# A change to a kernel

A Trainium2 kernel in Tile. Each change is traced through the code before it is run; then its result is given, and at the end why.

## The inputs

From the reference program:

~~~python
kernel_name = 'mk_seq_postln_d1_jaxref_r4_43dfb8'
~~~

The reference program's inputs, by name, type and shape:

~~~text
L0_attn_x: float32 [8, 1024, 256]
L0_attn_Wq: float32 [256, 1024]
L0_attn_bq: float32 [1024]
L0_attn_Wk: float32 [256, 1024]
L0_attn_bk: float32 [1024]
L0_attn_Wv: float32 [256, 1024]
L0_attn_bv: float32 [1024]
L0_attn_Wo: float32 [1024, 256]
L0_attn_bo: float32 [256]
L0_ffn_in_proj_w: float32 [768, 256]
L0_ffn_in_proj_b: float32 [768]
L0_ffn_out_proj_w: float32 [256, 256]
L0_ffn_out_proj_b: float32 [256]
L0_ffn_ln1_g: float32 [256]
L0_ffn_ln1_b: float32 [256]
L0_ffn_ln2_g: float32 [256]
L0_ffn_ln2_b: float32 [256]
L0_ffn_wg: float32 [256, 8]
L0_ffn_w1: float32 [8, 256, 1024]
L0_ffn_b1: float32 [8, 1024]
L0_ffn_w2: float32 [8, 1024, 256]
L0_ffn_b2: float32 [8, 256]
~~~

## The kernel

This version passes the check below. Parts that the changes do not touch are left out, as marked.

~~~python
from contextlib import ExitStack
import concourse.bass as bass
import concourse.tile as tile
from concourse import mybir
from concourse.masks import make_identity, make_upper_triangular
from concourse._compat import with_exitstack
FP = mybir.dt.float32
BF = mybir.dt.bfloat16
I32 = mybir.dt.int32
ET = mybir.EngineType
AF = mybir.ActivationFunctionType
ALU = mybir.AluOpType
AX = mybir.AxisListType
PSUM = bass.MemoryType.PSUM
P = 128
D = 256
DC = D // P
H1, C1 = 16, 64
HID = H1 * C1
L, N = 8, 1024
NT = L * N // P
NJ = N // P
E, FF = 8, 1024
FC = FF // P
CAP = L * N // E
RW = 2 * D + 1
EARLY = 2
EPS = 1e-5
MASKED = 1e30
@with_exitstack
def fused_kernel(ctx: ExitStack, tc: tile.TileContext, a: dict, out: bass.AP):
    nc = tc.nc
    const = ctx.enter_context(tc.tile_pool(name="const", bufs=1))
    small = ctx.enter_context(tc.tile_pool(name="small", bufs=4))
    ident = const.tile([P, P], FP, name="ident")
    make_identity(nc, ident)
    mhalf = const.tile([P, 1], FP, name="mhalf")
    nc.gpsimd.memset(mhalf, -0.5)
    dram = ctx.enter_context(tc.tile_pool(name="dram", bufs=1, space=bass.MemoryType.DRAM))
    x1_d = dram.tile([L * N, D], FP, name="x1_d")
    rows_d = dram.tile([L * N, RW], FP, name="rows_d")
    def norm_scalars(r):
        st = small.tile([P, 6], FP, name="st")
        nc.vector.bn_stats(out=st, in_=r)
        mv = small.tile([P, 2], FP, name="mv")
        nc.vector.bn_aggr(out=mv, in_=st)
        ve = small.tile([P, 1], FP, name="ve")
        nc.gpsimd.tensor_scalar(ve, mv[:, 1:2], EPS, None, ALU.add)
        rs = small.tile([P, 1], FP, name="rs")
        nc.gpsimd.tensor_tensor(rs, ve, mhalf, ALU.pow)
        return mv[:, 0:1], rs
    phase_a(tc, a, ident, x1_d, norm_scalars)
    late = ctx.enter_context(tc.tile_pool(name="late", bufs=1))
    keep = {
        "w12": late.tile([P, DC, E, D], FP, name="w12"),
        "acc": late.tile([P, E, D], FP, name="acc"),
        "hot": late.tile([P, E, NT], FP, name="hot"),
        "gain": late.tile([P, D], FP, name="gain"),
        "red": late.tile([P, NT], FP, name="red"),
    }
    constants(nc, late, keep)
    nc.scalar.dma_start(keep["gain"], a["ln2_g"].partition_broadcast(P))
    phase_b(tc, a, ident, x1_d, rows_d, keep, norm_scalars)
    phase_c(tc, a, ident, rows_d, keep, out)
def constants(nc, late, keep):
    def new(name, shape):
        keep[name] = late.tile(shape, FP, name=name)
        return keep[name]
    def count(name, shape, pattern, base, step):
        nc.gpsimd.iota(
            new(name, shape), pattern=pattern, base=base, channel_multiplier=step, allow_small_or_imprecise_dtypes=True
        )
    nc.gpsimd.memset(new("ones", [P, P]), 1.0)
    make_upper_triangular(nc, new("before", [P, P]), val=1.0, diag=False)
    rank = new("rank", [P, E])
# ... lines 76 to 81 left out
    count("place", [P, NT], [[P, NT]], 0, 1)
    count("column", [P, P], [[1, P]], 0, 0)
    nc.gpsimd.memset(new("quarter", [P, 1]), 0.25 * EPS)
def phase_a(tc, a, ident, x1_d, norm_scalars):
    nc = tc.nc
    G = 4
    NR = 4
    with (
        tc.tile_pool(name="aw", bufs=1) as wp,
        tc.tile_pool(name="ax", bufs=2) as xp,
        tc.tile_pool(name="ae", bufs=8) as ep,
        tc.tile_pool(name="aone", bufs=1) as op,
        tc.tile_pool(name="apair", bufs=3, space=PSUM) as pq,
        tc.tile_pool(name="aps", bufs=1, space=PSUM) as pps,
        tc.manual_schedule(),
    ):
        xT_d = a["xT"].rearrange("(c p) t -> p c t", p=P)
        x_d = a["x"].rearrange("(t p) d -> p t d", p=P)
        xT_of = {}
        def load(t):
            xT = xp.tile([P, DC, P], FP, name="xT")
            nc.sync.dma_start(xT, xT_d[:, :, t * P : (t + 1) * P])
            xT_of[t] = xT
        load(0)
        w, bias = {}, {}
        for n in ("k", "q", "v"):
            w[n] = wp.tile([P, DC, HID], FP, name=f"w{n}")
            nc.sync.dma_start(w[n], a[f"W{n}"].rearrange("(c p) f -> p c f", p=P))
        for n in ("k", "q"):
            bias[n] = wp.tile([P, HID], FP, name=f"b{n}")
            nc.scalar.dma_start(bias[n], a[f"b{n}"].partition_broadcast(P))
        nc.vector.tensor_scalar(bias["q"], bias["q"], C1**-0.5, None, ALU.mult)
        bv = wp.tile([P, HID // P], FP, name="bv")
        nc.scalar.dma_start(bv, a["bv"].rearrange("(c p) -> p c", p=P), allow_slow_non_contiguous=True)
        wo = wp.tile([P, HID // P, D], FP, name="wo")
        nc.sync.dma_start(wo, a["Wo"].rearrange("(c p) d -> p c d", p=P))
        bo = wp.tile([P, D], FP, name="bo")
        nc.scalar.dma_start(bo, a["bo"].partition_broadcast(P))
        sel = wp.tile([P, 4, 32], BF, name="sel")
        late = wp.tile([P, 32], BF, name="late")
        tri = ep.tile([P, 2, 512], FP, name="e")[:, 0, 0:P]
# ... lines 123 to 130 left out
        HH = HID // 2
        lim = {}
        for n, big in (("hi", 3e38), ("lo", -3e38)):
            lim[n] = wp.tile([P, HH], FP, name=f"lim_{n}")
            nc.vector.memset(lim[n], big)
            nc.vector.memset(lim[n].rearrange("p (h c) -> p h c", c=C1)[:, :, 0:1], -big)
        odd = wp.tile([P, 1], FP, name="odd")
        nc.vector.tensor_reduce(odd, ident.rearrange("p (t s) -> p s t", s=2)[:, 1, :], AX.X, ALU.add)
        minus = wp.tile([P, 4], FP, name="minus")
# ... lines 140 to 144 left out
        for i in range(2):
            Ls.append(wp.tile([P, 16, 4, 32], FP, name=f"L{i}"))
            R = wp.tile([P, 4, 8, C1], FP, name=f"R{i}")
            nc.gpsimd.memset(R, 0.0)
            Rs.append(R)
            V = wp.tile([P, 2, H1, 4, 32], FP, name=f"V{i}")
# ... lines 151 to 154 left out
        def preset(i):
            nc.vector.tensor_copy(Ls[i], minus[:, None, :, None].to_broadcast([P, 16, 4, 32]))
        preset(0)
        event = wp.tile([1, 1], FP, name="event")
        wait = mybir.DependencyInfo(mybir.DependencyClass.Sync, mybir.DependencyReason.DATA)
        nd = wp.tile([P, 2, HID], FP, name="nd")
        state = {}
        def proj_k(t, half):
            if half == 0:
                state["k", t] = xp.tile([P, HID], FP, name="k")
            k = state["k", t]
            cols = slice(half * 512, half * 512 + 512)
            ps = pps.tile([P, 512], FP, name="ps")
            for c in range(DC):
                nc.tensor.matmul(ps, xT_of[t][:, c, :], w["k"][:, c, cols], start=c == 0, stop=c == DC - 1)
            nc.vector.tensor_tensor(k[:, cols], ps, bias["k"][:, cols], ALU.add)
        def proj_v(t, half):
            if half == 0:
                state["vT", t] = op.tile([P, HID // P, P], FP, name="vT")
            vT = state["vT", t]
            ps = pps.tile([P, 512], FP, name="ps")
# ... lines 176 to 191 left out
        def spread_v(t, ww, part):
            src = state["vT", t].rearrange("p i (w u a b) -> p i w u a b", w=2, u=4, a=4)
            V = Vs[ww].rearrange("p j (i r) u (a b) -> p j i r u a b", r=2, a=4)
            for qd in (2 * part, 2 * part + 1):
                for aa in range(4):
                    nc.vector.tensor_copy(
                        V[32 * aa : 32 * aa + 32, qd % 2, :, qd // 2, :, aa, 0:4],
                        src[32 * qd : 32 * qd + 32, :, ww, :, aa, :],
                    )
        def proj_q(t, half):
            if half == 0:
                state["qm", t] = xp.tile([P, 2, HID], FP, name="qm")
            qm = state["qm", t]
            cols = slice(half * 512, half * 512 + 512)
            ps = pps.tile([P, 512], FP, name="ps")
            for c in range(DC):
                nc.tensor.matmul(ps, xT_of[t][:, c, :], w["q"][:, c, cols], start=c == 0, stop=c == DC - 1)
            nc.vector.scalar_tensor_tensor(
                qm[:, 0, cols], ps, C1**-0.5, bias["q"][:, cols], ALU.mult, ALU.add
            )
        def extrema(t, half):
            k = state["k", t]
            cols = slice(half * HH, half * HH + HH)
            hi = op.tile([P, HH], FP, name="hi")
            nc.vector.tensor_tensor_scan(hi, lim["hi"], k[:, cols], 0.0, ALU.min, ALU.max)
            lo = op.tile([P, HH], FP, name="lo")
            nc.vector.tensor_tensor_scan(lo, lim["lo"], k[:, cols], 0.0, ALU.max, ALU.min)
            state["hilo", t, half] = hi, lo
        def maxima(t, half):
            qm = state["qm", t]
            hi, lo = state["hilo", t, half]
            cols = slice(half * HH, half * HH + HH)
            nc.vector.tensor_tensor(hi, hi, qm[:, 0, cols], ALU.mult)
            nc.vector.tensor_tensor(lo, lo, qm[:, 0, cols], ALU.mult)
            nc.vector.tensor_tensor(qm[:, 1, cols], hi, lo, ALU.max)
        def build(t, r):
# ... lines 228 to 230 left out
            R = Rs[r % 2].rearrange("(x b s) c h i -> x b s c (h i)", b=4, s=2)
# ... lines 232 to 246 left out
        def gather(r):
            one = nc.gpsimd.memset(event, 0.0)
            for _, dma in state["moved"]:
                tc.add_manual_dep(one.ins, dma.ins.name, wait, reason="operands")
            state["ready", r % 2] = one, state["moved"]
        def scores(t, c, which):
# ... lines 253 to 255 left out
            pair = [pq.tile([P, 2, 512], FP, name="pair") for _ in range(2)]
# ... lines 257 to 271 left out
            for x, h in enumerate(heads):
                for u in range(4):
# ... lines 274 to 283 left out
                    tc.add_manual_dep(one.ins, ready.ins.name, wait, reason="operands")
# ... lines 285 to 288 left out
            for i in range(2):
                e = ep.tile([P, 2, 512], FP, name="e")
# ... lines 291 to 293 left out
        def sums(t, c, which):
            ww = c // 4
            h0 = (c % 4) * G
            ps = pps.tile([P, 512], FP, name="sum")
# ... lines 298 to 319 left out
            if which == 0:
                state["S", t, c] = xp.tile([P, 4, G, C1], FP, name="S")
            S = state["S", t, c]
# ... lines 323 to 334 left out
        def divide(t, part):
            if part == 0:
                state["att", t] = op.tile([P, HID], FP, name="att")
            att = state["att", t]
            cols = slice(part * 256, part * 256 + 256)
            nc.vector.reciprocal(att[:, cols], nd[:, 1, cols])
            nc.vector.tensor_tensor(att[:, cols], att[:, cols], nd[:, 0, cols], ALU.mult)
        def store(t):
            nc.sync.dma_start(x1_d[t * P : (t + 1) * P, :], state["x1o", t])
        def turn(t, half):
            if half == 0:
                state["attT", t] = op.tile([P, HID // P, P], FP, name="attT")
            att, attT = state["att", t], state["attT", t]
            ps = pps.tile([P, 512], FP, name="ps")
            for i in range(4):
                c = 4 * half + i
                nc.tensor.transpose(ps[:, i * P : (i + 1) * P], att[:, c * P : (c + 1) * P], ident)
            nc.scalar.copy(attT[:, 4 * half : 4 * half + 4, :], ps)
        def residual(t):
            xr = xp.tile([P, D], FP, name="xr")
            nc.sync.dma_start(xr, x_d[:, t, :])
            state["xr", t] = xr
        def residual_bias(t):
            xr = state["xr", t]
            nc.vector.tensor_tensor(xr, xr, bo, ALU.add)
        def output(t, half):
            attT = state["attT", t]
            if half == 0:
                state["po", t] = pps.tile([P, 512], FP, name="ps")
            ps = state["po", t]
            for c in range(4 * half, 4 * half + 4):
                nc.tensor.matmul(
                    ps[:, :D], attT[:, c, :], wo[:, c, :], start=c == 0, stop=c == HID // P - 1
                )
            if half == 1:
                r = op.tile([P, D], FP, name="r")
                nc.vector.tensor_tensor(r, ps[:, :D], state["xr", t], ALU.add)
                state["r", t] = r, norm_scalars(r)
        def normal(t):
            r, (mean, rs) = state["r", t]
            o = xp.tile([P, D], FP, name="x1o")
            nc.vector.tensor_scalar(o, r, mean, rs, ALU.subtract, ALU.mult)
            state["x1o", t] = o
# ... lines 378 to 381 left out
        after = {4: ("-", turn, 0), 5: ("-", turn, 1)}
# ... lines 383 to 399 left out
        def side(t, job):
            if job is None:
                return
            which, fn, *args = job
            tt = t + {"+": 1, "": 0, "-": -1, "--": -2}[which]
            if 0 <= tt < NT:
                fn(tt, *args)
# ... lines 407 to 421 left out
        before = None
        for t in range(NT + 1):
            live, more = t < NT, t + 1 < NT
            for c in range(8):
                if live:
                    scores(t, c, 2)
                if c % 2 == 1 and (live and c < 7 or more):
                    gather((c + 1) // 2 % 4)
                if before is not None:
                    sums(*before, 1)
                    before = None
                if c == 0 and more:
                    load(t + 1)
                if live and c % 2 == 0 and c < 6:
                    build(t, c // 2 + 1)
                elif c == 6 and more:
                    build(t + 1, 0)
                if c == 4 and t > 1:
                    store(t - 2)
                for job in fill_a.get(c, ()):
# ... lines 442 to 445 left out
                if live:
                    scores(t, c, 1)
                    sums(t, c, 0)
                    before = (t, c)
                for job in fill_b.get(c, ()):
                    side(t, job)
                side(t, after.get(c))
        normal(NT - 1)
        store(NT - 1)
def phase_b(tc, a, ident, x1_d, rows_d, keep, norm_scalars):
    nc = tc.nc
    HW = 64
    B = P // L
    NB = P // B
    with (
        tc.tile_pool(name="bw", bufs=1) as wp,
        tc.tile_pool(name="bgroup", bufs=2) as gp,
        tc.tile_pool(name="bx", bufs=3) as xp,
        tc.tile_pool(name="bwork", bufs=2) as kp,
        tc.tile_pool(name="bsc", bufs=2, space=PSUM) as p2,
        tc.tile_pool(name="bps", bufs=1, space=PSUM) as p1,
        tc.tile_pool(name="bfill", bufs=3, space=PSUM) as pf,
        tc.manual_schedule(),
    ):
        wi = wp.tile([P, DC, 3 * D], FP, name="wi")
        nc.scalar.dma_start(wi, a["in_wT"].rearrange("(c p) f -> p c f", p=P))
        bqk = wp.tile([P, 4], FP, name="bqk")
# ... lines 473 to 475 left out
        for n in ("in_b_v", "out_b", "ln1_g", "ln1_b", "ln2_b"):
            rows[n] = wp.tile([P, D], FP, name=f"row_{n}")
            nc.scalar.dma_start(rows[n], a[n].partition_broadcast(P))
        wout = wp.tile([P, DC, D], FP, name="wout")
        nc.sync.dma_start(wout, a["out_wT"].rearrange("(c p) f -> p c f", p=P))
        wg = wp.tile([P, DC, E], FP, name="wg")
        nc.sync.dma_start(wg, a["wg"].rearrange("(c p) e -> p c e", p=P))
        b1 = wp.tile([P, FC, E], FP, name="b1")
        nc.sync.dma_start(b1, a["b1T"].rearrange("(c p) e -> p c e", p=P))
        w12, acc = keep["w12"], keep["acc"]
        nc.gpsimd.memset(acc, 0.0)
        nc.sync.dma_start(acc[0:1].rearrange("p e d -> p (e d)"), a["b2"].rearrange("(o e) d -> o (e d)", o=1))
        rep = wp.tile([P, L, B], BF, name="rep")
        other = wp.tile([P, L, B], BF, name="other")
        nc.vector.memset(rep, 0.0)
        nc.vector.memset(other, 0.0)
        for h in range(2):
            r = slice(h * HW, h * HW + B)
            nc.vector.tensor_copy(rep[r], ident[r, None, r].to_broadcast([B, L, B]))
            nc.vector.tensor_scalar(other[r], rep[r], -1.0, MASKED, ALU.add, ALU.mult)
        G = {}
        x1_v = x1_d.rearrange("(l j p) d -> j p l d", p=P, j=NJ)
        rows_v = rows_d.rearrange("(l j p) d -> j p l d", p=P, j=NJ)
        hot_v = keep["hot"].rearrange("p e (l j) -> p j l e", j=NJ)
        red_v = keep["red"].rearrange("p (l j) -> p j l", j=NJ)
        def load_x(j):
            G["x", j] = xp.tile([P, L, D], FP, name="x")
            nc.sync.dma_start(G["x", j], x1_v[j])
        def turn_x(j, l0):
            if l0 == 0:
                G["xT", j] = wp.tile([P, DC, NB, L, B], FP, name="xT")
                G["qk", j] = gp.tile([P, DC, 2, N], FP, name="qk")
            ps = pf.tile([P, 512], FP, name="fill")
            for l in range(2):
                for c in range(DC):
                    n = 2 * l + c
                    nc.tensor.transpose(
                        ps[:, n * P : (n + 1) * P], G["x", j][:, l0 + l, c * P : (c + 1) * P], ident
                    )
            for l in range(2):
                nc.vector.tensor_copy(
                    G["xT", j][:, :, :, l0 + l, :],
                    ps[:, l * D : (l + 1) * D].rearrange("p (c b n) -> p c b n", c=DC, n=B),
                )
        def project_qk(j, c, which, half):
            xT = G["xT", j].rearrange("p c b l n -> p c (b l n)")
            cols = slice(half * 512, half * 512 + 512)
            ch = which * DC + c
            ps = pf.tile([P, 512], FP, name="fill")
            for d in range(DC):
                nc.tensor.matmul(
                    ps, wi[:, d, ch * P : (ch + 1) * P], xT[:, d, cols], start=d == 0, stop=d == DC - 1
                )
            nc.scalar.activation(
                G["qk", j][:, c, which, cols],
                ps,
                AF.Identity,
# ... lines 533 to 535 left out
        def project_v(j, b0):
            xT = G["xT", j].rearrange("p c b l n -> p c b (l n)")
            if b0 == 0:
                G["v", j] = gp.tile([P, NB, D], FP, name="v")
            ps = pf.tile([P, 512], FP, name="fill")
            for b in range(2):
                for d in range(DC):
                    nc.tensor.matmul(
                        ps[:, b * D : (b + 1) * D],
                        xT[:, d, b0 + b, :],
                        wi[:, d, 2 * D :],
                        start=d == 0,
                        stop=d == DC - 1,
                    )
            nc.vector.tensor_tensor(
                G["v", j][:, b0 : b0 + 2, :],
                ps.rearrange("p (b d) -> p b d", b=2),
                rows["in_b_v"][:, None, :].to_broadcast([P, 2, D]),
                ALU.add,
            )
        def scores(j, c, ib):
            qk = G["qk", j]
            sc = p2.tile([P, 2, 512], FP, name="sc")
            prs = [slice(h * HW, (h + 1) * HW) for h in range(2)]
            for h in range(2):
                nc.tensor.matmul(
                    sc[:, h, :].rearrange("p (b k) -> p b k", b=4),
                    rep[prs[h]].rearrange("p l n -> p (l n)"),
                    other[prs[h]].rearrange("p l n -> p (l n)")[:, None, :].to_broadcast([HW, 4, P]),
                    start=True,
                    stop=False,
                    skip_group_check=True,
                )
            for b in range(4):
                cols = slice((4 * ib + b) * P, (4 * ib + b + 1) * P)
                for h in range(2):
                    nc.tensor.matmul(
                        sc[:, h, b * P : (b + 1) * P],
                        qk[prs[h], c, 0, cols],
                        qk[prs[h], c, 1, cols],
                        start=False,
                        stop=b == 3,
                        skip_group_check=True,
                    )
            mx = kp.tile([P, 8], FP, name="mx")
            nc.vector.tensor_reduce(mx, sc.rearrange("p h (b k) -> p (h b) k", b=4), AX.X, ALU.max)
            nc.vector.tensor_scalar(mx, mx, -1.0, None, ALU.mult)
            s = kp.tile([P, 8, P], FP, name="s")
            sm = kp.tile([P, 8], FP, name="sm")
            return sc, mx, s, sm
        def weights(state, half):
            sc, mx, s, sm = state
            for g in range(4 * half, 4 * half + 4):
                nc.scalar.activation(
                    s[:, g, :],
                    sc[:, g // 4, (g % 4) * P : (g % 4 + 1) * P],
                    AF.Exp,
                    bias=mx[:, g : g + 1],
                    accum_out=sm[:, g : g + 1],
                )
        def normed(state):
            sc, mx, s, sm = state
            nc.vector.reciprocal(sm, sm)
            nc.vector.tensor_tensor(s, s, sm[:, :, None].to_broadcast([P, 8, P]), ALU.mult)
        def turn_s(state):
            pt, s = state[0], state[2]
            for g in range(8):
                nc.tensor.transpose(pt[:, g // 4, (g % 4) * P : (g % 4 + 1) * P], s[:, g, :], ident)
            sT = kp.tile([P, 8, P], FP, name="sT")
            nc.scalar.copy(sT, pt)
            return sT
        def weighted(j, c, ib, sT):
            if c == 0 and ib == 0:
                G["oT", j] = gp.tile([P, DC, L, P], FP, name="oT")
            ps = pf.tile([P, 512], FP, name="fill")
            for b in range(4):
                for h in range(2):
                    ch = (2 * c + h) * HW
                    nc.tensor.matmul(
                        ps[h * HW : (h + 1) * HW, b * P : (b + 1) * P],
                        G["v", j][:, 4 * ib + b, ch : ch + HW],
                        sT[:, 4 * h + b, :],
                        start=True,
                        stop=True,
                        skip_group_check=True,
                    )
            nc.scalar.copy(
                G["oT", j][:, c, :, 64 * ib : 64 * ib + 64].rearrange("p l (b n) -> p b l n", n=B),
                ps.rearrange("p (b l n) -> p b l n", b=4, n=B),
            )
        def residual(j, l0):
            xb = kp.tile([P, 2, D], FP, name="xb")
            nc.gpsimd.tensor_tensor(
                xb, G["x", j][:, l0 : l0 + 2, :], rows["out_b"][:, None, :].to_broadcast([P, 2, D]), ALU.add
            )
            return xb
        def output(j, l0):
            xb = residual(j, l0)
            ps = pf.tile([P, 512], FP, name="fill")
            for l in range(2):
                for c in range(DC):
                    nc.tensor.matmul(
                        ps[:, l * D : (l + 1) * D],
                        G["oT", j][:, c, l0 + l, :],
                        wout[:, c, :],
                        start=c == 0,
                        stop=c == DC - 1,
                    )
            r = kp.tile([P, 2, D], FP, name="r")
            nc.vector.tensor_tensor(r, ps.rearrange("p (l d) -> p l d", l=2), xb, ALU.add)
            G["r", j, l0] = r, [norm_scalars(r[:, l, :]) for l in range(2)]
        def normal(j, l0):
            r, sc = G["r", j, l0]
            yx = kp.tile([P, 2, 2 * D], FP, name="yx")
            y = yx[:, :, :D]
            G["y", j, l0] = y
            for l in range(2):
                nc.vector.tensor_scalar(y[:, l, :], r[:, l, :], sc[l][0], sc[l][1], ALU.subtract, ALU.mult)
            both = [P, 2, D]
            for n, op in (("ln1_g", ALU.mult), ("ln1_b", ALU.add)):
                nc.gpsimd.tensor_tensor(y, y, rows[n][:, None, :].to_broadcast(both), op)
            nc.gpsimd.tensor_tensor(
                yx[:, :, D:], G["x", j][:, l0 : l0 + 2, :], rows["ln2_b"][:, None, :].to_broadcast(both), ALU.add
            )
            nc.sync.dma_start(rows_v[j][:, l0 : l0 + 2, : 2 * D], yx)
        def turn_y(j, l0):
            y = G["y", j, l0]
            ps = pf.tile([P, 512], FP, name="fill")
            for l in range(2):
                for c in range(DC):
                    n = 2 * l + c
                    nc.tensor.transpose(
                        ps[:, n * P : (n + 1) * P], y[:, l, c * P : (c + 1) * P], ident
                    )
            yT = kp.tile([P, 4, P], FP, name="yT")
            nc.scalar.copy(yT, ps)
            G["yT", j, l0] = yT
        def logits(j, l0):
            yT = G["yT", j, l0]
            ps = pf.tile([P, 512], FP, name="fill")
            for l in range(2):
                for c in range(DC):
                    nc.tensor.matmul(
                        ps[:, l * E : (l + 1) * E],
                        yT[:, 2 * l + c, :],
                        wg[:, c, :],
                        start=c == 0,
                        stop=c == DC - 1,
                    )
            if l0 == 0:
                G["lg", j] = kp.tile([P, L, E], FP, name="lg")
            nc.vector.tensor_copy(
                G["lg", j][:, l0 : l0 + 2, :], ps[:, : 2 * E].rearrange("p (l e) -> p l e", l=2)
            )
        def over_experts(v):
            return v[:, :, None].to_broadcast([P, L, E])
        def exps(j):
            lg = G["lg", j]
            top = kp.tile([P, L], FP, name="top")
            nc.vector.tensor_reduce(top, lg, AX.X, ALU.max)
            nc.vector.tensor_tensor(lg, lg, over_experts(top), ALU.subtract)
            nc.scalar.activation(lg, lg, AF.Exp)
        def choice(j):
            lg = G["lg", j]
            total = kp.tile([P, L], FP, name="total")
            nc.vector.tensor_reduce(total, lg, AX.X, ALU.add)
            nc.vector.reciprocal(total, total)
            nc.vector.tensor_tensor(lg, lg, over_experts(total), ALU.mult)
            gate = kp.tile([P, L, 1], FP, name="gate")
            nc.vector.tensor_reduce(gate[:, :, 0], lg, AX.X, ALU.max)
            nc.sync.dma_start(rows_v[j][:, :, 2 * D :], gate, allow_slow_non_contiguous=True)
            rank = keep["rank"][:, None, :].to_broadcast([P, L, E])
            nc.vector.tensor_tensor(lg, lg, over_experts(gate[:, :, 0]), ALU.is_equal)
            nc.vector.tensor_tensor(lg, lg, rank, ALU.mult)
            nc.vector.tensor_reduce(red_v[:, j], lg, AX.X, ALU.max)
            nc.vector.tensor_tensor(hot_v[:, j], rank, over_experts(red_v[:, j]), ALU.is_equal)
        def load_expert(e, piece, w1=True):
            f0 = piece * 2 * P
            G["we", e, piece] = []
            for n in ("w1", "w2") if w1 else ("w2",):
                w = kp.tile([P, 2, D], FP, name=n)
                src = a["w1T" if n == "w1" else n][e, f0 : f0 + 2 * P, :]
                nc.sync.dma_start(w, src.rearrange("(c p) d -> p c d", p=P))
                G["we", e, piece].append(w)
        def expert(e, piece):
            w1, w2 = G["we", e, piece]
            if piece == 0:
                G["pw", e] = p1.tile([P, 512], FP, name="pw")
            pw = G["pw", e]
            for i in range(2):
                fc = piece * 2 + i
                for d in range(DC):
                    nc.tensor.matmul(
                        pw[:, d * D : (d + 1) * D],
                        w1[:, i, d * P : (d + 1) * P],
                        w2[:, i, :],
                        start=fc == 0 and d == 0,
                        stop=fc == FC - 1,
                        skip_group_check=True,
                    )
            expert_bias(e, piece)
            if piece == 3:
                nc.scalar.copy(w12[:, :, e, :], pw.rearrange("p (c d) -> p c d", c=DC))
            following = 4 * e + piece + 2
            if following < 4 * EARLY:
                load_expert(*divmod(following, 4))
        def expert_bias(e, piece):
            for i in range(2):
                fc = piece * 2 + i
                nc.vector.scalar_tensor_tensor(
                    acc[:, e, :], G["we", e, piece][-1][:, i, :], b1[:, fc, e : e + 1], acc[:, e, :], ALU.mult, ALU.add
                )
        def fills(j):
            o = [[], [], [], []]
            nxt, prv = j + 1, j - 1
            N = nxt < NJ
            O = prv >= 0
            X = 0 <= j < E - EARLY
            def put(part, ok, fn, *args):
                if ok:
                    o[part].append((fn, *args))
            put(0, N, turn_x, nxt, 0)
            put(0, N, turn_x, nxt, 2)
            put(0, N, turn_x, nxt, 4)
            put(0, O, output, prv, 0)
            put(0, N, turn_x, nxt, 6)
            put(0, O, output, prv, 2)
            put(0, X, expert_bias, EARLY + j, 0)
            put(0, O, normal, prv, 0)
            put(0, N, project_qk, nxt, 0, 0, 0)
            put(1, O, normal, prv, 2)
            put(1, O, turn_y, prv, 0)
            put(1, O, output, prv, 4)
            put(1, N, project_qk, nxt, 0, 0, 1)
            put(1, O, logits, prv, 0)
            put(1, O, normal, prv, 4)
            put(1, O, turn_y, prv, 2)
            put(1, X, expert_bias, EARLY + j, 1)
            put(1, N, project_v, nxt, 0)
            put(1, O, logits, prv, 2)
            put(1, N, project_qk, nxt, 0, 1, 0)
            put(2, O, turn_y, prv, 4)
            put(2, O, output, prv, 6)
            put(2, N, project_qk, nxt, 0, 1, 1)
            put(2, O, logits, prv, 4)
            put(2, O, normal, prv, 6)
            put(2, X, expert_bias, EARLY + j, 2)
            put(2, N, project_v, nxt, 2)
            put(2, N, project_qk, nxt, 1, 0, 0)
            put(2, N, project_v, nxt, 4)
            put(3, O, turn_y, prv, 6)
            put(3, N, project_qk, nxt, 1, 0, 1)
            put(3, N, project_v, nxt, 6)
            put(3, O, logits, prv, 6)
            put(3, O, exps, prv)
            put(3, X, expert_bias, EARLY + j, 3)
            put(3, N, project_qk, nxt, 1, 1, 0)
            put(3, O, choice, prv)
            put(3, N, project_qk, nxt, 1, 1, 1)
            if j == NJ - 1:
                for n in range(4):
                    for i in range(EARLY):
                        k = EARLY * n + i
                        put(n, True, expert, *divmod(k, 4))
            return o
        before = None
        for j in range(-1, NJ + 1):
            if j < 0:
                load_x(0)
                load_x(1)
            parts = fills(j)
            for n in range(4):
                work = list(parts[n])
                def some(k):
                    for _ in range(k):
                        if work and not (n == 0 and before and work[0][0] is output):
                            fn, *args = work.pop(0)
                            fn(*args)
                live = 0 <= j < NJ
                if live:
                    if j < E - EARLY:
                        load_expert(EARLY + j, n, False)
                    if j == NJ - 2 and n > 1:
                        load_expert(0, n - 2)
                    c, ib = divmod(n, 2)
# ... lines 821 to 833 left out
                if live:
                    before = j, c, ib, st
                if n == 2 and 0 <= j and j + 2 < NJ:
                    load_x(j + 2)
def phase_c(tc, a, ident, rows_d, keep, out):
    nc = tc.nc
    ST = CAP // P
    Q = 4
    NQ = NT // Q
    with (
        tc.tile_pool(name="cone", bufs=1) as op,
        tc.tile_pool(name="cwork", bufs=4) as kp,
        tc.tile_pool(name="crow", bufs=5) as gp,
        tc.tile_pool(name="cnorm", bufs=3) as np_,
        tc.tile_pool(name="cexp", bufs=3) as xp,
        tc.tile_pool(name="cp", bufs=3, space=PSUM) as pp,
        tc.tile_pool(name="cw", bufs=1, space=PSUM) as pw,
        tc.tile_pool(name="cq", bufs=4, space=PSUM) as pq,
        tc.manual_schedule(),
    ):
        hot, red, first, place = keep["hot"], keep["red"], keep["first"], keep["place"]
        flat = hot.rearrange("p e t -> p (e t)")
        def new(name, shape=(P, NT)):
            return op.tile(list(shape), FP, name=name)
        def tt(o, x, y, alu):
            nc.vector.tensor_tensor(o, x, y, alu)
        ex = {}
        def load(e):
            if e < E:
                ex[e] = [xp.tile([P, FC, D], FP, name=n) for n in ("w1", "w2")]
                for tile_, n in zip(ex[e], ("w1T", "w2")):
                    nc.sync.dma_start(tile_, a[n][e].rearrange("(c p) d -> p c d", p=P))
        def expert(e, fc):
            w1, w2 = ex[e]
            if fc == 0:
                ex["w", e] = pw.tile([P, DC * D], FP, name="pw")
# ... lines 870 to 883 left out
        def some(k):
            for _ in range(k):
                if pieces:
                    expert(*pieces.pop(0))
        for e in range(EARLY, EARLY + 3):
            load(e)
        p_in = pp.tile([P, 512], FP, name="ps")
        nc.tensor.matmul(p_in, keep["before"], flat, start=True, stop=True)
        p_tot = pp.tile([P, 512], FP, name="ps")
        nc.tensor.matmul(p_tot, keep["ones"], flat, start=True, stop=True)
# ... lines 894 to 906 left out
        p_over = pp.tile([P, 512], FP, name="ps")
        nc.tensor.matmul(p_over[:, :NT], keep["before"], over, start=True, stop=True)
        nc.tensor.matmul(p_over[:, NT : 2 * NT], keep["ones"], over, start=True, stop=True)
# ... lines 910 to 913 left out
        free = new("free", (P, E))
# ... lines 915 to 917 left out
        nc.vector.tensor_tensor_scan(skip, keep["ones"][:, :E], free, 0.0, ALU.mult, ALU.add)
# ... lines 919 to 932 left out
        ALL = [P, NT, E]
# ... lines 934 to 955 left out
        K, KD = 8, 2
        p_tok = pq.tile([P, 512], FP, name="pr")
        column = keep["column"]
        for k in range(NT // K):
            ts = slice(K * k, K * k + K)
            is_low = np_.tile([P, K, P], BF, name="is_low")
# ... lines 962 to 967 left out
            is_high = np_.tile([P, K, NT], BF, name="is_high")
# ... lines 969 to 974 left out
            both = np_.tile([P, K, 2, NT], BF, name="both")
# ... lines 976 to 995 left out
        token = op.tile([P, NT], I32, name="token")
# ... lines 997 to 1003 left out
        gap = op.tile([1, 1], FP, name="gap")
        def gather(q, i):
            if i == 0:
                st["g", q] = gp.tile([P, Q, RW], FP, name="g")
            t = Q * q + i
            nc.gpsimd.indirect_dma_start(
                out=st["g", q][:, i, :],
                out_offset=None,
                in_=rows_d,
                in_offset=bass.IndirectOffsetOnAxis(ap=token[:, t : t + 1], axis=0),
            )
        def turned(q, pair):
            g = st["g", q]
            pt = pp.tile([P, 512], FP, name="ps")
            for i in range(2):
                for c in range(DC):
                    n = 2 * i + c
                    nc.tensor.transpose(
                        pt[:, n * P : (n + 1) * P], g[:, 2 * pair + i, c * P : (c + 1) * P], ident
                    )
            xT = kp.tile([P, 4, P], FP, name="xT")
            nc.scalar.copy(xT, pt)
            st["xT", q, pair] = xT
        def product(q, pair):
            e = Q * q // ST
            xT = st["xT", q, pair]
            pr = pq.tile([P, 512], FP, name="pr")
# ... lines 1031 to 1049 left out
        def spread(q, k, i, row):
            turn = q + 1 + k
            if turn not in moments:
                moments[turn] = kp.tile([P, 2, Q, 2], FP, name="mv"), set()
            moments[turn][1].add(k)
            s6 = kp.tile([P, 6], FP, name="s6")
            nc.vector.bn_stats(out=s6, in_=row)
            nc.vector.bn_aggr(out=moments[turn][0][:, k, i, :], in_=s6)
        def blend(q, pair):
            g, pr = st["g", q], st["pr", q, pair]
            if pair == 0:
                st["gate", q] = kp.tile([P, Q], FP, name="gate")
                tt(st["gate", q], g[:, :, 2 * D], valid[:, Q * q : Q * q + Q], ALU.mult)
                st["z", q] = np_.tile([P, Q, D], FP, name="z")
# ... lines 1064 to 1074 left out
        def roots(turn):
            if turn in moments:
                mv, ks = moments[turn]
                mv = mv[:, min(ks) : max(ks) + 1]
                h = kp.tile([P, 2, Q], FP, name="h")[:, : len(ks)]
                nc.scalar.activation(h, mv[:, :, :, 1], AF.Sqrt, bias=keep["quarter"], scale=0.25)
                st["h", turn] = mv, h, min(ks)
        def scales(turn):
            if turn in moments:
                mv, h, k0 = st["h", turn]
                n = mv.shape[1]
                ve = kp.tile([P, 2, Q], FP, name="ve")[:, :n]
                rs = kp.tile([P, 2, Q], FP, name="rs")[:, :n]
                nm = kp.tile([P, 2, Q], FP, name="nm")[:, :n]
# ... lines 1089 to 1095 left out
        def normed(k, q):
            src, dst = st["zn"[k], q], np_.tile([P, Q, D], FP, name="no"[k])
            rs, nm = st["scale", k, q]
            for i in range(Q):
                nc.scalar.activation(
                    dst[:, i, :], src[:, i, :], AF.Identity, bias=nm[:, i : i + 1], scale=rs[:, i : i + 1]
                )
            st["no"[k], q] = dst
        def join(q):
            n = st["n", q]
            tt(n, n, keep["gain"][:, None, :].to_broadcast([P, Q, D]), ALU.mult)
            tt(n, n, st["g", q][:, :, D : 2 * D], ALU.add)
            for i in range(Q):
                spread(q, 1, i, n[:, i, :])
        def scatter(q, i):
# ... lines 1111 to 1119 left out
            for others in scattered:
                tc.declare_no_dep(one.ins, others.ins, reason="rows of their own")
            scattered.append(one)
        order = [
            (gather, -2, 0),
# ... lines 1125 to 1144 left out
        for r in range(-2, NQ + 2):
            for fn, d, *args in order:
                if d is None:
                    fn(*args or (r,))
                elif 0 <= r - d < NQ:
                    if fn is normed:
                        fn(*args, r - d)
                    else:
                        fn(r - d, *args)
def kernel(**inputs):
# ... lines 1155 to 1158 left out
    at = {n[len("L0_attn_") :]: x for n, x in v.items() if n.startswith("L0_attn_")}
    ff = {n[len("L0_ffn_") :]: x for n, x in v.items() if n.startswith("L0_ffn_")}
    x = at["x"].reshape(L * N, D)
    arrays = {
        "x": x,
        "xT": x.T,
        "Wo": at["Wo"],
        "bo": at["bo"],
        "in_wT": ff["in_proj_w"].T,
        "in_b_qk": ff["in_proj_b"][: 2 * D],
        "in_b_v": ff["in_proj_b"][2 * D :],
        "out_wT": ff["out_proj_w"].T,
        "out_b": ff["out_proj_b"],
        "w1T": ff["w1"].transpose(0, 2, 1),
        "w2": ff["w2"],
        "b1T": ff["b1"].T,
        "b2": ff["b2"],
        **{n: ff[n] for n in ("wg", "ln1_g", "ln1_b", "ln2_g", "ln2_b")},
    }
    for n in ("q", "k", "v"):
# ... lines 1179 to 1182 left out
    aps = {
        n[len("in_") :]: nc.dram_tensor(n, w.shape, mybir.dt.from_np(w.dtype), kind="ExternalInput").ap()
        for n, w in arrays.items()
    }
    out = nc.dram_tensor("out", (L * N, D), FP, kind="ExternalOutput").ap()
    with tile.TileContext(nc) as tc:
        fused_kernel(tc, aps, out)
    r = run(nc, [arrays], core_ids=[0])
    return r.results[0]["out"].reshape(L, N, D)
~~~

## The check

Each version is built for the chip and then run in the instruction-level simulator with its race detector on. The run must end, and the outputs must be finite and agree with the reference within bounds. A version can fail by a data race, a semaphore race, a deadlock, NaN or inf, wrong values, a read of memory that it has not written, or a refusal by the build. The simulator fills memory that was never written with NaN and refuses most reads of bytes that still belong to an earlier tile. Tile gives a tile its slot at its first write; tiles of one tag take their slots in the order in which the code first writes them, while other ready work may be reordered; a deadlock over slots is found when the kernel is built.

## Change 1, to the kernel above

~~~diff
--- before.py
+++ after.py
@@ -39,14 +39,15 @@
     dram = ctx.enter_context(tc.tile_pool(name="dram", bufs=1, space=bass.MemoryType.DRAM))
     x1_d = dram.tile([L * N, D], FP, name="x1_d")
     rows_d = dram.tile([L * N, RW], FP, name="rows_d")
-    def norm_scalars(r):
+    def norm_scalars(r, rs=None):
         st = small.tile([P, 6], FP, name="st")
         nc.vector.bn_stats(out=st, in_=r)
         mv = small.tile([P, 2], FP, name="mv")
         nc.vector.bn_aggr(out=mv, in_=st)
         ve = small.tile([P, 1], FP, name="ve")
         nc.gpsimd.tensor_scalar(ve, mv[:, 1:2], EPS, None, ALU.add)
-        rs = small.tile([P, 1], FP, name="rs")
+        if rs is None:
+            rs = small.tile([P, 1], FP, name="rs")
         nc.gpsimd.tensor_tensor(rs, ve, mhalf, ALU.pow)
         return mv[:, 0:1], rs
     phase_a(tc, a, ident, x1_d, norm_scalars)
@@ -476,8 +477,14 @@
         for n in ("in_b_v", "out_b", "ln1_g", "ln1_b", "ln2_b"):
             rows[n] = wp.tile([P, D], FP, name=f"row_{n}")
             nc.scalar.dma_start(rows[n], a[n].partition_broadcast(P))
-        wout = wp.tile([P, DC, D], FP, name="wout")
-        nc.sync.dma_start(wout, a["out_wT"].rearrange("(c p) f -> p c f", p=P))
+        wout = wp.tile([P, DC, D + E], FP, name="wout")
+        nc.sync.dma_start(wout[:, :, :D], a["out_wT"].rearrange("(c p) f -> p c f", p=P))
+        outw = wp.tile([P, DC, D], FP, name="outw")
+        nc.sync.dma_start(outw, a["out_w"].rearrange("(c p) f -> p c f", p=P))
+        cols = {}
+        for n in ("ln1_g", "ln1_b", "out_b"):
+            cols[n] = wp.tile([P, DC], FP, name=f"col_{n}")
+            nc.scalar.dma_start(cols[n], a[n].rearrange("(c p) -> p c", p=P), allow_slow_non_contiguous=True)
         wg = wp.tile([P, DC, E], FP, name="wg")
         nc.sync.dma_start(wg, a["wg"].rearrange("(c p) e -> p c e", p=P))
         b1 = wp.tile([P, FC, E], FP, name="b1")
@@ -498,6 +505,43 @@
         rows_v = rows_d.rearrange("(l j p) d -> j p l d", p=P, j=NJ)
         hot_v = keep["hot"].rearrange("p e (l j) -> p j l e", j=NJ)
         red_v = keep["red"].rearrange("p (l j) -> p j l", j=NJ)
+        ww = wp.tile([P, DC, 3, E], FP, name="ww")
+        wrow = wp.tile([P, 2, E], FP, name="wrow")
+        def column(n):
+            return cols[n][:, :, None].to_broadcast([P, DC, E])
+        def center():
+            w = ww[:, :, 0, :]
+            nc.vector.tensor_tensor(w, wg, column("ln1_g"), ALU.mult)
+            ps = pf.tile([P, 512], FP, name="fill")
+            for c in range(DC):
+                nc.tensor.matmul(ps[:, :E], keep["ones"], w[:, c, :], start=c == 0, stop=c == DC - 1)
+            mean = wp.tile([P, E], FP, name="mean")
+            nc.vector.tensor_scalar(mean, ps[:, :E], 1.0 / D, None, ALU.mult)
+            nc.vector.tensor_tensor(w, w, mean[:, None, :].to_broadcast([P, DC, E]), ALU.subtract)
+            nc.vector.tensor_tensor(ww[:, :, 1, :], w, column("out_b"), ALU.mult)
+            nc.vector.tensor_tensor(ww[:, :, 2, :], wg, column("ln1_b"), ALU.mult)
+        def beside():
+            ps = pf.tile([P, 512], FP, name="fill")
+            for k in range(DC):
+                for c in range(DC):
+                    nc.tensor.matmul(
+                        ps[:, k * E : (k + 1) * E],
+                        outw[:, c, k * P : (k + 1) * P],
+                        ww[:, c, 0, :],
+                        start=c == 0,
+                        stop=c == DC - 1,
+                    )
+            sums = ps[:, DC * E : (DC + 2) * E]
+            for c in range(DC):
+                nc.tensor.matmul(
+                    sums,
+                    keep["ones"],
+                    ww[:, c, 1:, :].rearrange("p k e -> p (k e)"),
+                    start=c == 0,
+                    stop=c == DC - 1,
+                )
+            nc.vector.tensor_copy(wout[:, :, D:], ps[:, : DC * E].rearrange("p (k e) -> p k e", k=DC))
+            nc.vector.tensor_copy(wrow, sums.rearrange("p (k e) -> p k e", k=2))
         def load_x(j):
             G["x", j] = xp.tile([P, L, D], FP, name="x")
             nc.sync.dma_start(G["x", j], x1_v[j])
@@ -629,26 +673,45 @@
                 xb, G["x", j][:, l0 : l0 + 2, :], rows["out_b"][:, None, :].to_broadcast([P, 2, D]), ALU.add
             )
             return xb
-        def output(j, l0):
-            xb = residual(j, l0)
+        def logits_x(j):
             ps = pf.tile([P, 512], FP, name="fill")
-            for l in range(2):
+            for l in range(L):
                 for c in range(DC):
                     nc.tensor.matmul(
-                        ps[:, l * D : (l + 1) * D],
-                        G["oT", j][:, c, l0 + l, :],
-                        wout[:, c, :],
+                        ps[:, l * E : (l + 1) * E],
+                        G["xT", j][:, c, :, l, :],
+                        ww[:, c, 0, :],
                         start=c == 0,
                         stop=c == DC - 1,
                     )
-            r = kp.tile([P, 2, D], FP, name="r")
-            nc.vector.tensor_tensor(r, ps.rearrange("p (l d) -> p l d", l=2), xb, ALU.add)
-            G["r", j, l0] = r, [norm_scalars(r[:, l, :]) for l in range(2)]
+            lg = gp.tile([P, L, E], FP, name="lg")
+            nc.vector.tensor_tensor(
+                lg,
+                ps[:, : L * E].rearrange("p (l e) -> p l e", l=L),
+                wrow[:, None, 0, :].to_broadcast([P, L, E]),
+                ALU.add,
+            )
+            G["lg", j] = lg
+        def output(j, l):
+            if l == 0:
+                G["rs", j] = gp.tile([P, L], FP, name="rs")
+            if l % 2 == 0:
+                G["r", j, l] = kp.tile([P, 2, D], FP, name="r"), residual(j, l), []
+            r, xb, scalars = G["r", j, l - l % 2]
+            r, xb = r[:, l % 2, :], xb[:, l % 2, :]
+            ps = pf.tile([P, 512], FP, name="fill")
+            for c in range(DC):
+                nc.tensor.matmul(
+                    ps[:, : D + E], G["oT", j][:, c, l, :], wout[:, c, :], start=c == 0, stop=c == DC - 1
+                )
+            nc.vector.tensor_tensor(r, ps[:, :D], xb, ALU.add)
+            lg = G["lg", j][:, l, :]
+            nc.vector.tensor_tensor(lg, ps[:, D : D + E], lg, ALU.add)
+            scalars.append(norm_scalars(r, G["rs", j][:, l : l + 1]))
         def normal(j, l0):
-            r, sc = G["r", j, l0]
+            r, _, sc = G["r", j, l0]
             yx = kp.tile([P, 2, 2 * D], FP, name="yx")
             y = yx[:, :, :D]
-            G["y", j, l0] = y
             for l in range(2):
                 nc.vector.tensor_scalar(y[:, l, :], r[:, l, :], sc[l][0], sc[l][1], ALU.subtract, ALU.mult)
             both = [P, 2, D]
@@ -658,39 +721,12 @@
                 yx[:, :, D:], G["x", j][:, l0 : l0 + 2, :], rows["ln2_b"][:, None, :].to_broadcast(both), ALU.add
             )
             nc.sync.dma_start(rows_v[j][:, l0 : l0 + 2, : 2 * D], yx)
-        def turn_y(j, l0):
-            y = G["y", j, l0]
-            ps = pf.tile([P, 512], FP, name="fill")
-            for l in range(2):
-                for c in range(DC):
-                    n = 2 * l + c
-                    nc.tensor.transpose(
-                        ps[:, n * P : (n + 1) * P], y[:, l, c * P : (c + 1) * P], ident
-                    )
-            yT = kp.tile([P, 4, P], FP, name="yT")
-            nc.scalar.copy(yT, ps)
-            G["yT", j, l0] = yT
-        def logits(j, l0):
-            yT = G["yT", j, l0]
-            ps = pf.tile([P, 512], FP, name="fill")
-            for l in range(2):
-                for c in range(DC):
-                    nc.tensor.matmul(
-                        ps[:, l * E : (l + 1) * E],
-                        yT[:, 2 * l + c, :],
-                        wg[:, c, :],
-                        start=c == 0,
-                        stop=c == DC - 1,
-                    )
-            if l0 == 0:
-                G["lg", j] = kp.tile([P, L, E], FP, name="lg")
-            nc.vector.tensor_copy(
-                G["lg", j][:, l0 : l0 + 2, :], ps[:, : 2 * E].rearrange("p (l e) -> p l e", l=2)
-            )
         def over_experts(v):
             return v[:, :, None].to_broadcast([P, L, E])
         def exps(j):
             lg = G["lg", j]
+            nc.vector.tensor_tensor(lg, lg, over_experts(G["rs", j]), ALU.mult)
+            nc.vector.tensor_tensor(lg, lg, wrow[:, None, 1, :].to_broadcast([P, L, E]), ALU.add)
             top = kp.tile([P, L], FP, name="top")
             nc.vector.tensor_reduce(top, lg, AX.X, ALU.max)
             nc.vector.tensor_tensor(lg, lg, over_experts(top), ALU.subtract)
@@ -754,43 +790,44 @@
             def put(part, ok, fn, *args):
                 if ok:
                     o[part].append((fn, *args))
+            last = not N and not X and not 0 <= j < NJ
+            put(0, j < 0, center)
             put(0, N, turn_x, nxt, 0)
             put(0, N, turn_x, nxt, 2)
             put(0, N, turn_x, nxt, 4)
             put(0, O, output, prv, 0)
             put(0, N, turn_x, nxt, 6)
-            put(0, O, output, prv, 2)
+            put(0, j < 0, beside)
+            put(0, O, output, prv, 1)
             put(0, X, expert_bias, EARLY + j, 0)
             put(0, O, normal, prv, 0)
             put(0, N, project_qk, nxt, 0, 0, 0)
+            put(0, O, output, prv, 2)
+            put(1, O, output, prv, 3)
+            put(1, N, project_qk, nxt, 0, 0, 1)
             put(1, O, normal, prv, 2)
-            put(1, O, turn_y, prv, 0)
+            put(1, N, logits_x, nxt)
             put(1, O, output, prv, 4)
-            put(1, N, project_qk, nxt, 0, 0, 1)
-            put(1, O, logits, prv, 0)
-            put(1, O, normal, prv, 4)
-            put(1, O, turn_y, prv, 2)
             put(1, X, expert_bias, EARLY + j, 1)
             put(1, N, project_v, nxt, 0)
-            put(1, O, logits, prv, 2)
+            put(1, O, output, prv, 5)
             put(1, N, project_qk, nxt, 0, 1, 0)
-            put(2, O, turn_y, prv, 4)
+            put(1, O, normal, prv, 4)
             put(2, O, output, prv, 6)
             put(2, N, project_qk, nxt, 0, 1, 1)
-            put(2, O, logits, prv, 4)
-            put(2, O, normal, prv, 6)
+            put(2, O, output, prv, 7)
             put(2, X, expert_bias, EARLY + j, 2)
             put(2, N, project_v, nxt, 2)
+            put(2, O and not last, normal, prv, 6)
             put(2, N, project_qk, nxt, 1, 0, 0)
             put(2, N, project_v, nxt, 4)
-            put(3, O, turn_y, prv, 6)
+            put(3, O, exps, prv)
             put(3, N, project_qk, nxt, 1, 0, 1)
             put(3, N, project_v, nxt, 6)
-            put(3, O, logits, prv, 6)
-            put(3, O, exps, prv)
             put(3, X, expert_bias, EARLY + j, 3)
+            put(3, O, choice, prv)
+            put(3, last, normal, prv, 6)
             put(3, N, project_qk, nxt, 1, 1, 0)
-            put(3, O, choice, prv)
             put(3, N, project_qk, nxt, 1, 1, 1)
             if j == NJ - 1:
                 for n in range(4):
@@ -1168,6 +1205,7 @@
         "in_b_qk": ff["in_proj_b"][: 2 * D],
         "in_b_v": ff["in_proj_b"][2 * D :],
         "out_wT": ff["out_proj_w"].T,
+        "out_w": ff["out_proj_w"],
         "out_b": ff["out_proj_b"],
         "w1T": ff["w1"].transpose(0, 2, 1),
         "w2": ff["w2"],
~~~

### Trace

1. The diff, in order.
 - `norm_scalars(r, rs=None)`: the `rs` target may be supplied; otherwise tag `rs` of `small`, bufs 4.
 - Weights: `wout` grows to [128, 2, 264]; new `outw` [128, 2, 256] and three `cols` tiles [128, 2], all in `bw`.
 - `ww`, `wrow`, `mean` in `bw`; `center` and `beside` each use one `fill` bank.
 - `logits_x(j)`: a `fill` bank, and `lg` now in `bgroup` (bufs 2) instead of `bwork`.
 - `output(j, l)`: one row group per call, 264 PSUM columns, `rs` in `bgroup`, `r` and `xb` at even `l`.
 - `normal` unpacks three fields; `turn_y` and `logits` go, with tag `yT`.
 - `exps` gains a multiply and an add.
 - `fills` is reordered, with `last`; the host passes `out_w`.

2. `norm_scalars`. Phase A passes no `rs` and behaves as before. In phase B the GpSimd `pow` writes `G["rs", j][:, l : l + 1]`, an SBUF fp32 column, with all operands in SBUF. GpSimd may not touch PSUM and does not here. `normal` reads the same column as `sc[l][1]`. All eight columns are written by `output(j, 0)` to `output(j, 7)` before `exps(j)` reads the tile.

3. Space. Additions in `bw` are 2048 B for `outw`, 64 B in `wout`, 192 B for `ww`, and small tiles. Removing `yT` with two buffers gives back 4096 B. The total does not grow in a way that matters. PSUM stays at 4 + 1 + 3 = 8 banks.

4. `center` at j = -1. `w = wg * ln1_g` reads the DMA-loaded `cols` and `wg`. The matmul with `keep["ones"]`, written in `constants`, sums over partitions and both chunks, and `1.0 / D` gives the mean over 256 rows. Subtraction yields centred weights, so (r - mean)·w equals r·(w - wbar). `ww[..., 1, :]` and `ww[..., 2, :]` carry `out_b` and `ln1_b`. Each third-axis slice used later is written here, before `beside`.

5. `beside` places groups in one bank: columns 0-7, 8-15, and 16-31 for `sums`. Does each `start` harm its neighbour? The Trainium skill's PSUM page says `first_mm` clears bits over the bank and leaves data alone. Each pair over `c` finishes before the next group starts, so no open group loses its bits. `outw[d, i]` contracted over d is the right product for `oT`'s rows i, landing in `wout[:, k, D:]`. The first reader of that slice is `output(0, 0)` at j = 1.

6. `logits_x` orientation. The stationary `G["xT", j][:, c, :, l, :]` is [128, 8, 16], that is 128 columns in order (b n). `turn_x` writes `"p (c b n) -> p c b n"` of a transposed block, so column 16b+n is token p. Its output of 8 columns per l fills 64 columns of one bank. `wrow[:, None, 0, :]` was written by `beside` in part 0 at j = -1, before part 1.

7. `output` widths: 264 fp32 columns are 1056 B, inside one 2 KiB bank. VectorE reads one PSUM input each in `tensor_tensor(r, ps[:, :D], xb)` and `tensor_tensor(lg, ps[:, D : D + E], lg)`. That is allowed.

8. Rotation of `r` and `xb`, bufs 2. The order is output 0, 1, normal 0, output 2 | output 3, normal 2, output 4, 5, normal 4 | output 6, 7, normal 6. `r(4)` wants `r(0)`, whose last reader `normal(prv, 0)` is earlier. `r(6)` wants `r(2)`, likewise finished. `mv` with four slots holds 0..3 at most when `normal(prv, 2)` comes. These counts hold.

9. Rotation of `rs` in `bgroup`: `rs(prv)` is first written by `output(prv, 0)` at iteration j and last read by `exps(prv)` in part 3 of the same j. One is live at a time.

10. Rotation of `xT`, bufs 1. The new reader `logits_x(nxt)` is in part 1 of iteration j; the next `turn_x` is in part 0 of j+1. It is read before replacement. The three `x` slots hold j-1, j and j+1, and `load_x(j + 2)` follows part 2, where `normal(prv, 6)` is placed. That release is available if part 2 is fully drained there; the draining lines are partly left out.

11. Rotation of `lg`, tag in `bgroup`, bufs 2. Writer: `logits_x(nxt)` in part 1 of iteration j. Last reader: `choice` of the same group, run as `choice, prv`, so in part 3 two iterations later. By hand:
 - j = -1, part 1: `logits_x(0)` takes slot A for `lg(0)`.
 - j = 0, part 1: `logits_x(1)` takes slot B for `lg(1)`. `O` is false, so nothing consumes `lg(0)`.
 - j = 1, part 0: `output(0, 0)`, `output(0, 1)`, `output(0, 2)` read and write `lg(0)`. Part 1 runs `output(0, 3)`, `normal(0, 2)`, then `logits_x(2)`, whose `lg(2)` needs a third slot.
 
 `lg(0)` still has `output(0, 4)` to `output(0, 7)`, `exps(0)` and `choice(0)` ahead. `lg(1)` has all its outputs ahead at j = 2. Neither slot is free.

12. Is there an earlier release that closes this? A tile's release depends on all its accessors, and `G["lg", j]` is one tile updated in place through `choice`. The VectorE add that first writes `lg(2)` stands before the VectorE adds of `output(0, 4)`, and the phase is under `tc.manual_schedule()`. The VectorE queue is strict FIFO by the Trainium skill's TensorE page. So the add waits for a release that only later VectorE instructions can give.

13. Could reordering save it? If the scheduler moved `output(0, 4)` through `choice(0)` ahead of the add, the two remaining `fill` banks would allow progress. The manual schedule speaks for the written order. In that order the old placement needed only one `lg` at a time: `logits(prv, 0)` to `choice(prv)` in one iteration. Other `bgroup` tags need two: `qk(nxt)` beside `qk(j)`, `oT(j)` beside `oT(prv)`. Only `lg` reaches three.

14. Remaining places. `exps` computes rs*(sum) + bias in the right order before the maximum. `last` is true only at j = 8, where `normal(7, 6)` moves to part 3 and nothing later needs its slots sooner. `out_w` is d-major, matching step 5.

15. Weighing. Algebra, shapes, PSUM use and first writes hold as printed. The fault is the slot cycle on `lg` at j = 1: three live tiles on two buffers, with the release behind the blocked VectorE write. It is met when the kernel is built. The doubt left is how freely the manual schedule may reorder. The forecast is a deadlock over slots.

Verdict before the run: it deadlocks (chance of passing: 9 in 100).

### Result

The version was refused by the build.

~~~text
AssertionError: matmul: the stationary operand (lhsT) lowers to [[2048, 128], [128, 8], [1, 16]], which must be a [K, M] pattern with exactly one free dimension (got 3 dims including the partition dim); slice or rearrange lhsT so its free dims merge (the compiler back end: "RHS AP can only have one free dimension")
  line 64, in fused_kernel: phase_b(tc, a, ident, x1_d, rows_d, keep, norm_scalars)
  line 870, in phase_b: some(len(work))
  line 850, in some: fn(*args)
  line 680, in logits_x: nc.tensor.matmul(
~~~

## Trying a fix

The message rejects the stationary operand of `logits_x`: its free part is 8 blocks of 16 elements, and the blocks are 128 elements apart. `xT` is [P, DC, NB, L, B], so the added line `G["xT", j][:, c, :, l, :]` fixes `l` between `b` and `n`; a step of L*B = 128 does not merge with a run of 16. Step 6 judged the token order and missed this. Each row group needs a [P, 128] operand whose free dims merge into one, with column 16b+n. A copy inside `logits_x` supplies it and leaves the layout that `project_v` needs. The other printed stationary operands of the change are contiguous. Steps 11 and 12 also hold: `lg(0)`, `lg(1)` and `lg(2)` are live together at j = 1, so `lg` needs three buffers, which pool `bx` has.

~~~diff
--- before.py
+++ after.py
@@ -677,13 +677,15 @@
             ps = pf.tile([P, 512], FP, name="fill")
             for l in range(L):
+                xl = kp.tile([P, DC, P], FP, name="xl")
+                nc.scalar.copy(xl.rearrange("p c (b n) -> p c b n", n=B), G["xT", j][:, :, :, l, :])
                 for c in range(DC):
                     nc.tensor.matmul(
                         ps[:, l * E : (l + 1) * E],
-                        G["xT", j][:, c, :, l, :],
+                        xl[:, c, :],
                         ww[:, c, 0, :],
                         start=c == 0,
                         stop=c == DC - 1,
                     )
-            lg = gp.tile([P, L, E], FP, name="lg")
+            lg = xp.tile([P, L, E], FP, name="lg")
             nc.vector.tensor_tensor(
                 lg,
~~~

Each `xl[:, c, :]` is one run of 128 columns in token order. Its two buffers take 2048 B, less than the 4096 B that `yT` gave back. A third `xl` waits only for matmuls already issued, so no cycle arises. Three `lg` slots cover groups j-1, j and j+1, and the oldest is released by `choice` before the next write. What remains is a slot order in the left-out draining lines, or routing values near a tie; both seem smaller risks. Chance of passing: 84 in 100.

The patched version passed the check.

The run confirms the operand repair and shows no further fault; the patched version was not run on a chip. The patch cures the fault for the check and keeps the change's folded logits, at the price of eight ScalarE copies per group. `turn_x` could make a contiguous copy from its PSUM tile instead. No run tested the `lg` hunk alone, so the deadlock that it guards against is argued, not shown.

## Why change 1 failed

The rule that decides the case comes from the message: a stationary operand may have one free dimension, so the build looks at steps as well as counts. The lines before the change kept it: `project_v` merges `(l n)` into one run before it slices, and the removed `logits` read `yT[:, 2 * l + c, :]`, a contiguous copy made for that purpose. The change read the interleaved tile itself.

On a chip. The build refuses this version, so no program exists and nothing reaches a chip.

The trace in hindsight. Step 6 went wrong. It wrote that the stationary operand is "[128, 8, 16], that is 128 columns in order (b n)" and took the count and the order as enough, without forming the steps. The contrast was printed in `project_v`, which rearranges to `"p c b l n -> p c b (l n)"` before its stationary slice. Step 15's claim that the shapes hold fell with it.

The forecast rested on steps 11 to 13, the slot cycle on `lg`. The count of three live tiles on two buffers holds. Whether it would deadlock was not run, because the build stopped at the operand first, and the patched version has three buffers: `lg(3)` is first written at j = 2, after `choice(0)` in part 3 of j = 1.

Step 9 has a smaller slip: at j = 8, `last` places `normal(7, 6)` after `exps(7)`, so `normal`, not `exps`, is the last reader of that `rs`. One `rs` is still live at a time.

To carry over. When a change makes a slice of an interleaved tile the stationary operand of a matmul, write out its [step, count] pairs and check that the free dimensions merge into one. A correct element count and order is not enough.
